# A change to a kernel

A Trainium2 kernel in raw Bass. Each change is traced through the code before it is run; then its result is given, and at the end why.

## The inputs

From the reference program:

~~~python
kernel_name = 'mk_adj_resnorm_d2_adj_r2_d1f286'
~~~

The reference program's inputs, by name, type and shape:

~~~text
x: float32 [128, 64, 256]
adj: bool [128, 64, 64]
L0_gnn_Wq: float32 [256, 256]
L0_gnn_bq: float32 [256]
L0_gnn_Wk: float32 [256, 256]
L0_gnn_bk: float32 [256]
L0_gnn_Wv: float32 [256, 256]
L0_gnn_bv: float32 [256]
L0_gnn_Wo: float32 [256, 256]
L0_gnn_bo: float32 [256]
L1_gnn_W: float32 [4, 256, 256]
L1_gnn_bW: float32 [4, 256]
L1_gnn_attn: float32 [4, 256, 256]
L1_gnn_A_w: float32 [256, 1024]
L1_gnn_fc_w: float32 [256, 256]
L1_gnn_g1_w: float32 [256, 256]
L1_gnn_g2_w: float32 [256, 256]
L1_gnn_gbias: float32 [256]
~~~

## The kernel

This version passes the check below. Parts that the changes do not touch are left out, as marked.

~~~python
import numpy as np
import concourse.bass as bass
from concourse import mybir
from contextlib import ExitStack
F32 = mybir.dt.float32
F32R = mybir.dt.float32r
BF16 = mybir.dt.bfloat16
U8 = mybir.dt.uint8
ACT = mybir.ActivationFunctionType
ALU = mybir.AluOpType
AX = mybir.AxisListType
GRAPHS, S, D = 128, 64, 256
P = 128
HEADS, HD = 8, 32
H2 = 4
NG = 8
NP = NG // 2
TOK = NG * S
GROUPS = GRAPHS // NG
DC = D // P
JB = HEADS // 2
KC = H2 * DC
SCALE = float(1.0 / np.sqrt(HD))
NEG = 1.0e9
EPS = 1e-5
BANKS = 4
SCORES_FROM = 1
EXP_AFTER = (4, 5, 7)
SETUP = 22
A_BANK = {"q0": 0, "q1": 1, "k0": 2, "k1": 3, "score0": 0, "score1": 1, "score2": 2, "score3": 3, "v0": 0,
          "probT0": 1, "probT1": 2, "probT2": 3, "probT3": 0, "v1": 1, "attn00": 2, "attn01": 3, "attn10": 0, "attn11": 1,
          "y0": 2, "y1": 3, "hT0": 0, "hT1": 1}
B_BANK = {"T0": 2, "T1": 3, "T2": 0, "T3": 1, "T4": 2, "T5": 3, "T6": 0, "T7": 1, "hf0": 2,
          "adj0": 3, "adj1": 0, "U000": 1, "U001": 2, "U010": 3, "U011": 0, "U100": 1, "U101": 2, "U110": 3, "U111": 0,
          "hf1": 1,
          "cat0": 2, "cat1": 3, "cat2": 0, "cat3": 1, "cat4": 2, "cat5": 3, "cat6": 0, "cat7": 1,
          "ha0": 2, "ha1": 3, "z0": 0, "z1": 1, "R0": 0, "R1": 1}
BANK_OF = {"A": A_BANK, "B": B_BANK}
U_TILES = [(q2, c, b) for q2 in range(2) for c in range(DC) for b in range(2)]
def stage_kernel(nc, x, xT, adjS, adjT, masks, eye, wq, bq, wk, bk, wv, bv, wo, bo,
                 Wn, attn, AwT, fcn, g1T, g2T, gb, out):
    ctx = ExitStack()
    with ctx:
        def sem(name):
            return ctx.enter_context(nc.semaphore(name))
# ... lines 46 to 62 left out
        Wq, Wk, Wv, Wo = (pair(n, [P, DC, D]) for n in ("wq", "wk", "wv", "wo"))
        Wt = pair("wt", [P, DC, H2 * D])
        G = pair("g", [P, DC, H2 * D])
# ... lines 66 to 68 left out
        bias_q, bias_k, bias_v = (sb(n, [P, DC]) for n in ("bias_q", "bias_k", "bias_v"))
        bo_all = sb("bo_all", [P, D])
        ident = sb("ident", [P, P])
        mask_static = sb("mask_static", [P, JB - 1, S], BF16)
        eye2 = sb("eye2", [P, S])
        half = sb("half", [P, NP])
        x_hi, x_lo = pair("x", [P, DC, TOK])
        r_q, r_S, r_PT = region(4096), region(8192), region(8192)
        qT = at("qT", [P, DC, TOK], F32, r_q)
        Abuf = at("Abuf", [P, NP, H2, S], F32, r_q)
        kT = sb("kT", [P, DC, TOK])
# ... lines 80 to 101 left out
        adjS_u8 = sb("adjS_u8", [P, NG, S], U8)
        adj_or = sb("adj_or", [P, NG, S], BF16)
        adjT_u8 = sb("adjT_u8", [P, NP, S], U8)
        mx = sb("mx", [P, JB, NG])
        den = sb("den", [P, JB, NG])
# ... lines 107 to 109 left out
        W_nat = at("W_nat", [P, DC * H2, D + 1], F32, r_cat)
        attn_nat = at("attn_nat", [P, DC, H2, D], F32, r_cat + 8256)
        M1 = at("M1", [P, DC, H2, D], F32, r_cat + 16448)
# ... lines 113 to 116 left out
        raw_q, raw_k, raw_v, raw_o = (at(n, [P, DC, D], F32, r_U + 2048 * i)
                                      for i, n in enumerate(("raw_q", "raw_k", "raw_v", "raw_o")))
        raw_A = at("raw_A", [P, KC, D], F32, r_U + 8192)
        raw_g2 = at("raw_g2", [P, DC, D], F32, r_U + 16384)
        raw_m = at("raw_m", [P, JB - 1, S], F32, r_U + 18432)
        w_sum = at("w_sum", [P, DC * H2], F32, r_U + 19200)
        w_off = at("w_off", [P, DC * H2], F32, r_U + 19232)
# ... lines 124 to 127 left out
        BANK = {"A": bankA, "B": bankB}
        fullA, takenA, fullB, takenB = ([sem(f"{n}{b}") for b in range(BANKS)]
                                        for n in ("fullA", "takenA", "fullB", "takenB"))
# ... lines 131 to 138 stand in the diff
        sum_W, off_W, W_ready, sum_fc, fc_ready = (
            sem(n) for n in ("sum_W", "off_W", "W_ready", "sum_fc", "fc_ready"))
        set_full, set_read, set_hi, ff_hi, ff_ready = (
            sem(n) for n in ("set_full", "set_read", "set_hi", "ff_hi", "ff_ready"))
        x_hi_ready, x_ready, or_ready, mask_ready, xb_ready = (
            sem(n) for n in ("x_hi_ready", "x_ready", "or_ready", "mask_ready", "xb_ready"))
        max_ready, shifted, exp_ready, sum_ready, den_ready, probs_ready = (
            sem(n) for n in ("max_ready", "shifted", "exp_ready", "sum_ready", "den_ready", "probs_ready"))
        at_hi_ready, stats1_ready, mv1_ready, root1, from1_ready, h_ready, hT_hi_ready, hT_ready = (
            sem(n) for n in ("at_hi_ready", "stats1_ready", "mv1_ready", "root1", "from1_ready",
                             "h_ready", "hT_hi_ready", "hT_ready"))
        tanh_ready, A_ready, U_hi_ready, cat_hi_ready, haT_hi_ready, haT_ready, gate_tanh = (
            sem(n) for n in ("tanh_ready", "A_ready", "U_hi_ready", "cat_hi_ready", "haT_hi_ready",
                             "haT_ready", "gate_tanh"))
        e_ready, resT_ready, res_ready, stats2_ready, mv2_ready, root2, rstd2_ready, out_ready = (
            sem(n) for n in ("e_ready", "resT_ready", "res_ready", "stats2_ready", "mv2_ready", "root2",
                             "rstd2_ready", "out_ready"))
        passed = sem("passed")
# ... lines 157 to 164 left out
        def claim(pe, which, name, g):
            b, count = before(which, name, g)
            if not isinstance(count, int) or count > 0:
                pe.wait_ge(TAKEN[which][b], count)
            return BANK[which][b]
        def filled(ins, which, name):
            ins.then_inc(FULL[which][BANK_OF[which][name]], 1)
        def await_tile(eng, which, name, g):
            b, count = before(which, name, g)
            eng.wait_ge(FULL[which][b], count + 1)
            return BANK[which][b]
        def take(ins, which, name):
            ins.then_inc(TAKEN[which][BANK_OF[which][name]], 1)
# ... lines 178 to 180 left out
        def later(g):
            return not isinstance(g, int) or g > 0
        def whole(eng, turn):
            turn(0, None, True)
            turn(1, 0, True)
            with eng.Fori(2, GROUPS - 1) as i:
# ... lines 187 to 193 stand in the diff
            return t.rearrange("p (q b n) -> p b q n", q=NP, b=2)
        def of_graph(t, c, b):
            return even_first(t[:, c, :])[:, b, :, :]
# ... lines 197 to 200 left out
        def _(sp):
            def load(dst, src, s):
                sp.dma_start(dst, src).then_inc(s, 16)
            def xT_load(g):
                load(x_raw[:], xT[bass.ds(g, 1)].rearrange("o p c t -> (o p) c t"), xT_in)
            def adjS_load(g):
                for half_ in range(2):
                    load(adjS_u8[half_ * S:half_ * S + S], adjS[bass.ds(g, 1)].rearrange("o s b t -> (o s) b t"), adjS_in)
            def x_load(g):
                load(y[:], x[bass.ds(g, 1)].rearrange("o p t d -> t (o p) d"), x_in)
# ... lines 211 to 225 stand in the diff
                load(dst[:], src.to_broadcast([P, D]), rows_in)
            load(fc_nat[:], fcn, gate_in)
            load(g1_raw[:], g1T, gate_in)
            load(raw_A[:], AwT, late_in)
            load(raw_g2[:], g2T, late_in)
            def adjT_load(g):
                if later(g):
                    sp.wait_ge(A_ready, g * 2)
                    carried(sp)
                load(adjT_u8[:], adjT[bass.ds(g, 1)].rearrange("o m p n -> (o m) p n"), adjT_in)
            def next_loads(g):
                for c in range(DC):
                    for b in range(2):
                        await_taken(sp, "A", f"attn{c}{b}", g - 1)
# ... lines 240 to 243 left out
                adjS_load(g)
# ... lines 245 to 252 left out
            def turn(A, B, more):
                if B is not None:
                    adjT_load(B)
                    if later(B):
# ... lines 257 to 264 left out
        def _(pe):
# ... lines 266 to 269 left out
            def dense(out, terms, first=True, last=True):
                for n, (a, b, asel, bsel) in enumerate(terms):
                    ins = product(out, a, b, asel, bsel, first and n == 0, last and n == len(terms) - 1)
                return ins
            def set_bank(n):
# ... lines 275 to 293 stand in the diff
                        ins = pe.matmul(bank[:, 0:D], M1[:, pc, hh, dc * P:dc * P + P],
                                        W_nat[:, pc * H2 + hh, 0:D], start=pc == 0, stop=pc == DC - 1)
                    ins.then_inc(set_full, 1)
            def W_transposed():
                for n in range(4):
                    dc, two = n // 2, n % 2
                    bank = set_bank(16 + n)
                    for i in range(4):
                        hh, oc = 2 * two + i // DC, i % DC
                        ins = pe.transpose(bank[:, i * P:i * P + P], W_nat[:, oc * H2 + hh, dc * P:dc * P + P], ident[:])
                    ins.then_inc(set_full, 1)
            def gate_weights():
                pe.wait_ge(fc_ready, 1)
                pe.wait_ge(gate_in, 16 * 2)
                bank = set_bank(20)
                for dc in range(DC):
                    for oc in range(DC):
                        ins = pe.transpose(bank[:, dc * D + oc * P:dc * D + oc * P + P],
                                           fc_nat[:, oc, dc * P:dc * P + P], ident[:])
                ins.then_inc(set_full, 1)
                bank = set_bank(21)
                for dc in range(DC):
                    for oc in range(DC):
# ... lines 317 to 332 stand in the diff
                bank = claim(pe, "A", f"v{t2}", g)
                for q in range(2):
                    p = 2 * t2 + q
                    ins = dense(bank[:, q * D:q * D + D], [
                        ((x_hi, x_lo), Wv, lambda t, k=k: tile_cols(t[:, k, :], p), lambda t, k=k: t[:, k, :])
                        for k in range(DC)])
                filled(ins, "A", f"v{t2}")
            def scores(g, banks, graphs):
# ... lines 341 to 343 left out
                if 0 in graphs:
                    for j in banks:
                        claim(pe, "A", f"score{j}", g)
                for b in graphs:
                    for c in range(DC):
                        for j in banks:
                            rows = slice(HD * j, HD * j + HD)
                            ins = pe.matmul(bank_of("A", f"score{j}")[c * S:c * S + S, b * S:b * S + S],
                                            qT[rows, c, b * S:b * S + S], kT[rows, c, b * S:b * S + S],
                                            start=True, stop=True)
# ... lines 354 to 359 stand in the diff
                    for p in range(NP):
                        ins = pe.transpose(bank[:, p * P:p * P + P], tile_cols(probs[:, j, :], p), ident[:])
                    filled(ins, "A", f"probT{j}")
            def attention(g):
                for n in ("probT1", "probT2", "probT3", "v1"):
                    await_taken(pe, "A", n, g)
                for c in range(DC):
                    for b in range(2):
                        claim(pe, "A", f"attn{c}{b}", g)
                    carried(pe)
                    for p in range(NP):
                        for j in range(JB):
                            for b in range(2):
                                ins = pe.matmul(bank_of("A", f"attn{c}{b}")[HD * j:HD * j + HD, p * S:p * S + S],
                                                v[b * S:b * S + S, p, c * P + HD * j:c * P + HD * j + HD],
                                                PT[b * S:b * S + S, j, p, c * S:c * S + S], start=True, stop=True)
                                if p == NP - 1 and j == JB - 1:
                                    filled(ins, "A", f"attn{c}{b}")
            def project(g):
                if not later(g):
                    pe.wait_ge(weights_ready, 4)
                for c in range(DC):
                    for b in range(2):
                        await_taken(pe, "A", f"attn{c}{b}", g)
                for t2 in range(2):
                    bank = claim(pe, "A", f"y{t2}", g)
                    for q in range(2):
                        p = 2 * t2 + q
                        ins = dense(bank[:, q * D:q * D + D], [
                            ((at_hi, at_lo), Wo, lambda t, k=k: tile_cols(t[:, k, :], p), lambda t, k=k: t[:, k, :])
                            for k in range(DC)])
                    filled(ins, "A", f"y{t2}")
            def h_T(g):
                pe.wait_ge(h_ready, g * NP + NP)
                for c in range(DC):
                    bank = claim(pe, "A", f"hT{c}", g)
                    for p in range(NP):
                        ins = pe.transpose(tile_cols(bank[:], p), h[:, p, c * P:c * P + P], ident[:])
                    filled(ins, "A", f"hT{c}")
            def T_tile(g, n):
# ... lines 400 to 407 stand in the diff
                filled(dense(bank[:], [
# ... lines 409 to 414 stand in the diff
                    for k in range(DC)]), "B", f"hf{c}")
            def adj_scores(g):
                for n in range(KC - BANKS, KC):
                    await_taken(pe, "B", f"T{n}", g)
                pe.wait_ge(hT_ready, g + 1)
                for q2 in range(2):
                    bank = claim(pe, "B", f"adj{q2}", g)
                    for q in range(2):
                        for k in range(DC):
                            for b in range(2):
                                first = (2 * (2 * q2 + q) + b) * S
                                ins = pe.matmul(
                                    bank[b * S:b * S + S, q * D:q * D + D].rearrange("p (h n) -> p h n", h=H2),
                                    hT[:, k, first:first + S], T[:, k, :, first:first + S], start=k == 0, stop=k == DC - 1)
                    filled(ins, "B", f"adj{q2}")
            def gathered(g, q2):
                pe.wait_ge(A_ready, g * 2 + (q2 + 1))
                for c in range(DC):
                    for b in range(2):
                        claim(pe, "B", f"U{q2}{c}{b}", g)
                    carried(pe)
                    for q in range(2):
                        for b in range(2):
                            p, rows = 2 * q2 + q, slice(b * S, b * S + S)
                            bank = bank_of("B", f"U{q2}{c}{b}")[:].rearrange("p (h q n) -> p h q n", h=H2, q=2)
                            ins = pe.matmul(bank[:, :, q, :], h[rows, p, c * P:c * P + P], Abuf[rows, p, :, :],
                                            start=True, stop=True)
                            if q == 1:
                                filled(ins, "B", f"U{q2}{c}{b}")
            def heads_out(g, ns):
                if 0 in ns:
                    for q2, c, b in U_TILES[-BANKS:]:
                        await_taken(pe, "B", f"U{q2}{c}{b}", g)
                for n in ns:
                    bank = claim(pe, "B", f"cat{n}", g)
                    filled(dense(bank[:], [
# ... lines 451 to 456 stand in the diff
                        if c == 0:
                            await_taken(pe, "B", f"cat{k}", g)
                        ins = product(bank[:], Aw, (cat_hi, cat_lo), lambda t: t[:, k, c * P:c * P + P],
                                      lambda t: t[:, k, :], k == 0, k == KC - 1)
                    filled(ins, "B", f"ha{c}")
            def gate_h(g):
                for c in range(DC):
                    bank = claim(pe, "B", f"z{c}", g)
                    dense(bank[:], [
# ... lines 466 to 468 left out
            def gate_a(g):
                pe.wait_ge(haT_ready, g * DC + DC)
                for c in range(DC):
                    filled(dense(bank_of("B", f"z{c}")[:], [
                        (G2, (haT_hi, haT_lo), lambda t, k=k: t[:, k, c * P:c * P + P], lambda t, k=k: t[:, k, :])
                        for k in range(DC)], first=False), "B", f"z{c}")
            def res_T(g):
                pe.wait_ge(resT_ready, g * DC + DC)
                for q2 in range(2):
                    bank = claim(pe, "B", f"R{q2}", g)
                    for q in range(2):
                        for c in range(DC):
                            ins = pe.transpose(bank[:, q * D + c * P:q * D + c * P + P],
                                               tile_cols(rT[:, c, :], 2 * q2 + q), ident[:])
# ... lines 483 to 502 stand in the diff
                    if A is not None and 0 <= n - SCORES_FROM < 4:
                        two, part = (n - SCORES_FROM) // 2 * 2, (n - SCORES_FROM) % 2 * (NG // 2)
# ... lines 505 to 508 left out
                if A is not None:
                    values(A, 0)
                gathered(B, 1)
                if A is not None:
                    probs_T(A, range(JB))
                    values(A, 1)
                h_fc(B, 1)
                if A is not None:
                    attention(A)
# ... lines 518 to 521 left out
                h_a(B)
                gate_h(B)
                if A is not None:
# ... lines 525 to 531 stand in the diff
        def _(act):
            def x_split(g):
                act.wait_ge(xT_in, g * 16 + 16)
                act.activation(x_hi[:], x_raw[:], ACT.Copy).then_inc(x_hi_ready, 1)
            def early():
                for n, (w, raw) in enumerate(((Wq, raw_q), (Wk, raw_k), (Wv, raw_v))):
                    act.wait_ge(early_in[n], 16)
# ... lines 539 to 560 stand in the diff
            def W_high():
                for n in range(4):
                    dc, two = n // 2, n % 2
                    act.wait_ge(set_full, 16 + n + 1)
                    act.activation(Wt[0][:, dc, two * 2 * D:two * 2 * D + 2 * D], bankB[n][:], ACT.Copy).then_inc(set_hi, 1)
            def gate_high():
                act.wait_ge(set_full, 21)
# ... lines 568 to 579 stand in the diff
            def exps(g, j):
                act.wait_ge(shifted, g * JB + (j + 1))
                act.activation(probs[:, j, :], probs[:, j, :], ACT.Exp, scale=SCALE).then_inc(exp_ready, 1)
            def probs_T(g, js):
                for j in js:
                    bank = await_tile(act, "A", f"probT{j}", g)
                    take(act.activation(PT[:, j, :, :], bank[:].rearrange("p (q s) -> p q s", q=NP), ACT.Copy),
                         "A", f"probT{j}")
            def attention(g):
                for c in range(DC):
                    for b in range(2):
                        bank = await_tile(act, "A", f"attn{c}{b}", g)
                        act.activation(of_graph(at_hi, c, b), bank[:, 0:D].rearrange("p (q s) -> p q s", q=NP), ACT.Identity,
                                       bias=bias_v[:, c:c + 1]).then_inc(at_hi_ready, 1)
            def h_T(g):
                for c in range(DC):
                    bank = await_tile(act, "A", f"hT{c}", g)
                    act.activation(hT_hi[:, c, :], bank[:], ACT.Copy).then_inc(hT_hi_ready, 1)
            def T_out(g, n):
                bank = await_tile(act, "B", f"T{n}", g)
                take(act.activation(T[:, n % DC, n // DC, :], bank[:], ACT.Copy), "B", f"T{n}")
            def h_fc(g, c):
                bank = await_tile(act, "B", f"hf{c}", g)
                take(act.activation(hf[:, c, :], bank[:], ACT.Copy), "B", f"hf{c}")
            def adj_tanh(g):
                for q2 in range(2):
                    bank = await_tile(act, "B", f"adj{q2}", g)
                    ins = act.activation(Abuf[:, 2 * q2:2 * q2 + 2, :, :],
                                         bank[:].rearrange("p (q h n) -> p q h n", q=2, h=H2), ACT.Tanh)
                    take(ins, "B", f"adj{q2}")
            def U_high(g, q2):
                if q2 == 0 and later(g):
                    act.wait_ge(stored, g * 16)
                    carried(act)
                for c in range(DC):
                    for b in range(2):
                        bank = await_tile(act, "B", f"U{q2}{c}{b}", g)
                        first = b * D + q2 * P
                        act.activation(U_hi[:, c, :, first:first + P], bank[:].rearrange("p (h t) -> p h t", h=H2),
                                       ACT.Copy).then_inc(U_hi_ready, 1)
            def cat_high(g, ns):
                for n in ns:
                    bank = await_tile(act, "B", f"cat{n}", g)
                    act.activation(cat_hi[:, n, :], bank[:], ACT.Relu).then_inc(cat_hi_ready, 1)
            def h_a(g):
                for c in range(DC):
                    bank = await_tile(act, "B", f"ha{c}", g)
                    act.activation(haT_hi[:, c, :], bank[:], ACT.Copy).then_inc(haT_hi_ready, 1)
            def gate(g):
                for c in range(DC):
                    bank = await_tile(act, "B", f"z{c}", g)
                    ins = act.activation(th[:, c, :], bank[:], ACT.Tanh, scale=0.5)
                    take(ins, "B", f"z{c}")
            def res_out(g):
                if later(g):
                    act.wait_ge(stored, g * 16)
                    carried(act)
                for q2 in range(2):
                    bank = await_tile(act, "B", f"R{q2}", g)
                    take(act.activation(res[:, 2 * q2:2 * q2 + 2, :], pairs_of(bank), ACT.Copy), "B", f"R{q2}")
# ... lines 640 to 660 stand in the diff
                    if A is not None and n in EXP_AFTER:
                        exps(A, EXP_AFTER.index(n))
                h_fc(B, 0)
                if A is not None:
                    exps(A, JB - 1)
                adj_tanh(B)
                U_high(B, 0)
                if A is not None:
                    values(A, 0)
                U_high(B, 1)
                if A is not None:
                    probs_T(A, range(JB))
                    values(A, 1)
                h_fc(B, 1)
                if A is not None:
                    attention(A)
# ... lines 677 to 679 left out
                cat_high(B, range(KC // 2, KC))
                h_a(B)
                if A is not None:
# ... lines 683 to 689 stand in the diff
        def _(dve):
            def low(out, bank, hi, bias=0.0, op=ALU.add):
                return dve.scalar_tensor_tensor(out=out, in0=bank, scalar=bias, in1=hi.bitcast(F32), op0=op,
# ... lines 693 to 699 stand in the diff
            def early_low(n, w, raw):
                dve.wait_ge(early_hi, n + 1)
                dve.tensor_tensor(w[1][:], raw[:], w[0][:].bitcast(F32), ALU.subtract).then_inc(weights_ready, 1)
            def early():
                early_low(0, Wq, raw_q)
# ... lines 705 to 712 stand in the diff
                dve.wait_ge(sum_W, 1)
                dve.tensor_tensor(w_off[:], W_nat[:, :, D], w_sum[:], ALU.subtract).then_inc(off_W, 1)
                dve.wait_ge(off_W, 1)
                dve.scalar_tensor_tensor(out=W_nat[:, :, 0:D], in0=w_off[:].unsqueeze(2).to_broadcast([P, DC * H2, D]),
                                         scalar=1.0 / D, in1=W_nat[:, :, 0:D], op0=ALU.mult, op1=ALU.add) \
                   .then_inc(W_ready, 1)
            def shifted_fc():
                dve.wait_ge(gate_in, 16 * 2)
                dve.tensor_reduce(fc_sum[:], fc_nat[:], AX.X, ALU.add).then_inc(sum_fc, 1)
# ... lines 722 to 729 stand in the diff
                    low(lo, bankB[n % BANKS][:, 0:D], hi).then_inc(set_read, 1)
            def W_low():
                for n in range(4):
# ... lines 733 to 735 left out
                    low(lo, bankB[n][:], hi).then_inc(set_read, 1)
            def gate_low():
                hi, lo = (t[:, :, 0:D] for t in FF)
                dve.wait_ge(set_hi, 13)
                low(lo, pairs_of(bankB[0]), hi).then_inc(set_read, 1)
                dve.wait_ge(rows_in, 16 * 2)
                dve.wait_ge(set_full, 22)
                dve.scalar_tensor_tensor(out=ff_sum[:], in0=gb_all[:].unsqueeze(1).to_broadcast([P, DC, D]),
                                         scalar=1.0 / D, in1=pairs_of(bankB[1]), op0=ALU.mult, op1=ALU.add) \
                   .then_inc(set_read, 1)
                dve.wait_ge(ff_hi, 1)
                dve.tensor_tensor(FF[1][:, :, D:2 * D], ff_sum[:], FF[0][:, :, D:2 * D].bitcast(F32), ALU.subtract) \
                   .then_inc(ff_ready, 1)
            def shift(g, j):
                bank = await_tile(dve, "A", f"score{j}", g)
                if j == 0 and not later(g):
                    dve.wait_ge(consts_ready, 2)
                if j == JB - 1:
                    dve.wait_ge(mask_ready, g + 1)
                m = adj_or[:] if j == JB - 1 else mask_static[:, j:j + 1, :].to_broadcast([P, NG, S])
                view = probs[:, j, :].rearrange("p (b t) -> p b t", b=NG)
                take(dve.tensor_tensor(view, bank[:].rearrange("p (b t) -> p b t", b=NG), m, ALU.add),
# ... lines 758 to 760 left out
                dve.wait_ge(max_ready, g * JB + (j + 1))
                dve.tensor_tensor(view, view, mx[:, j, :].unsqueeze(2).to_broadcast([P, NG, S]), ALU.subtract) \
                   .then_inc(shifted, 1)
            def total(g, j):
                dve.wait_ge(exp_ready, g * JB + (j + 1))
                dve.tensor_reduce(den[:, j, :], probs[:, j, :].rearrange("p (b t) -> p b t", b=NG), AX.X,
                                  ALU.add).then_inc(sum_ready, 1)
                dve.wait_ge(sum_ready, g * JB + (j + 1))
# ... lines 769 to 793 left out
            def attention(g):
                for c in range(DC):
                    for b in range(2):
                        bank = bank_of("A", f"attn{c}{b}")[:, 0:D].rearrange("p (q s) -> p q s", q=NP)
                        dve.wait_ge(at_hi_ready, g * 4 + (2 * c + b + 1))
                        take(low(of_graph(at_lo, c, b), bank, of_graph(at_hi, c, b), bias_v[:, c:c + 1]),
                             "A", f"attn{c}{b}")
# ... lines 801 to 804 left out
            def moments(g, src, stats, mv, stats_sem, mv_sem):
                for p in range(NP):
                    dve.bn_stats(stats[:, p, :], src[:, p, :]).then_inc(stats_sem, 1)
# ... lines 808 to 811 left out
            def residual(g):
                dve.wait_ge(xb_ready, g + 1)
                for t2 in range(2):
                    bank = await_tile(dve, "A", f"y{t2}", g)
                    part = y[:, 2 * t2:2 * t2 + 2, :]
                    take(dve.tensor_tensor(part, pairs_of(bank), part, ALU.add), "A", f"y{t2}")
# ... lines 818 to 820 left out
            def new_h(g):
                dve.wait_ge(from1_ready, g + 1)
                for p in range(NP):
                    dve.tensor_scalar(h[:, p, :], y[:, p, :], from1[:, p:p + 1], rstd1[:, p:p + 1], ALU.subtract,
                                      ALU.mult).then_inc(h_ready, 1)
            def h_T(g):
                for c in range(DC):
                    dve.wait_ge(hT_hi_ready, g * DC + (c + 1))
                    take(low(hT_lo[:, c, :], bank_of("A", f"hT{c}")[:], hT_hi[:, c, :]), "A", f"hT{c}")
            def h_a(g, c):
# ... lines 831 to 836 left out
                take(dve.tensor_tensor(new, even_first(hT[:, c, :]), bank[:].rearrange("p (b q n) -> p b q n", b=2, q=NP),
# ... lines 838 to 853 left out
                    dve.tensor_scalar(res[:, p, :], res[:, p, :], mv2[:, p, 0:1], rstd2[:, p:p + 1], ALU.subtract,
                                      ALU.mult).then_inc(out_ready, 1)
            def turn(A, B, more):
# ... lines 857 to 872 stand in the diff
                    norm(B - 1)
                if A is not None:
                    softmax(A)
                masked(B)
                U_low(B)
                if A is not None:
                    attention(A)
# ... lines 880 to 883 left out
                if A is not None:
                    new_h(A)
                cat_low(B, range(KC - 2, KC))
                h_a(B, 0)
                if more:
                    mask(A + 1)
# ... lines 890 to 896 left out
        def _(pool):
            pool.memset(half[:], -0.5).then_inc(consts_ready, 1)
            def x_low(g):
                pool.wait_ge(x_hi_ready, g + 1)
                pool.tensor_tensor(x_lo[:], x_raw[:], x_hi[:].bitcast(F32), ALU.subtract).then_inc(x_ready, 1)
            def mask(g):
                pool.wait_ge(or_ready, g + 1)
                carried(pool)
                pool.tensor_scalar(adj_or[:], adj_or[:], NEG, -NEG, ALU.mult, ALU.add).then_inc(mask_ready, 1)
            def late():
                for n, (w, raw) in enumerate(((Aw, raw_A), (G2, raw_g2))):
                    pool.wait_ge(late_hi, n + 1)
                    pool.tensor_tensor(w[1][:], raw[:], w[0][:].bitcast(F32), ALU.subtract).then_inc(late_ready, 1)
            def hT_whole(g):
                for c in range(DC):
                    await_taken(pool, "A", f"hT{c}", g)
                if later(g):
# ... lines 914 to 925 stand in the diff
                    pool.tensor_tensor(view, view, den[:, j, :].unsqueeze(2).to_broadcast([P, NG, S]), ALU.mult) \
                        .then_inc(probs_ready, 1)
            def root_1(g):
# ... lines 929 to 941 left out
                pool.wait_ge(root2, g + 1)
                pool.tensor_tensor(rstd2[:], rstd2[:], half[:], ALU.pow).then_inc(rstd2_ready, 1)
# ... lines 944 to 953 stand in the diff
                if later(B):
# ... lines 955 to 960 stand in the diff
                    root_1(A)
                if more:
                    mask(A + 1)
# ... lines 964 to 967 left out
def kernel(**inputs):
# ... lines 969 to 974 left out
    def heads_first(w):
        return w.reshape(JB, 2, HD, -1).transpose(1, 0, 2, 3).reshape(D, -1)
    sq = np.arange(S)
    r, f = sq // 8, sq % 8
    dr, df = np.abs(r[:, None] - r[None]), np.abs(f[:, None] - f[None])
    diag = np.eye(S, dtype=bool)
    static = [df == 0, dr == 0, (r[:, None] - f[:, None]) == (r - f)[None], (r[:, None] + f[:, None]) == (r + f)[None],
              ((dr == 2) & (df == 1)) | ((dr == 1) & (df == 2)) | diag, (dr <= 1) & (df <= 1)]
    masks = np.where(np.stack(static), 0.0, -NEG).astype(np.float32)
    masks = masks.reshape(JB - 1, 2, S, S).transpose(1, 2, 0, 3).reshape(P, JB - 1, S)
    W, bW = a["L1_gnn_W"], a["L1_gnn_bW"]
    arrays = {
        "x": x.reshape(GROUPS, NP, P, D),
        "xT": x.reshape(GROUPS, TOK, DC, P).transpose(0, 3, 2, 1),
        "adjS": adj.reshape(GROUPS, NG, S, S).transpose(0, 2, 1, 3),
# ... lines 990 to 1012 left out
~~~

## The check

Each version is built for the chip and then run in the instruction-level simulator with its race detector on. The run must end, and the outputs must be finite and agree with the reference within bounds. A version can fail by a data race, a semaphore race, a deadlock, NaN or inf, wrong values, a read of memory that it has not written, or a refusal by the build. The simulator fills memory that was never written with NaN and refuses most reads of bytes that still belong to an earlier tile. The race detector takes semaphore waits and drains, with what follows from them, as order. Queue order serves between TensorE's matmuls and transposes, except in the row-tile case below; on another engine it does not order a compute instruction's write after an earlier compute instruction's read, whatever the distance. It also counts as data races, when nothing orders them, two engines on one PSUM bank and 32-partition quadrant, reads included; two matmuls from different row tiles of one tiling mode into one bank and quadrant; and two Pool instructions in which different Q7 cores both read or both write the same 16 partitions, the cores being counted from each operand's start partition. A wait on an engine's compute instruction covers its earlier compute instructions. Most reads of SBUF or PSUM bytes last written under another tensor's name are refused, padding included.

## Change 1, to the kernel above

~~~diff
--- before.py
+++ after.py
@@ -131,8 +131,9 @@
         FULL = {"A": fullA, "B": fullB}
         TAKEN = {"A": takenA, "B": takenB}
         early_in = [sem(f"early_in{n}") for n in range(4)]
-        nat_in, attn_in, late_in, const_in, gate_in, rows_in = (
-            sem(n) for n in ("nat_in", "attn_in", "late_in", "const_in", "gate_in", "rows_in"))
+        nat_in, attn_in, late_in, bias_in, mask_in, eye_in, ident_in, gate_in, rows_in = (
+            sem(n) for n in ("nat_in", "attn_in", "late_in", "bias_in", "mask_in", "eye_in", "ident_in", "gate_in",
+                             "rows_in"))
         xT_in, x_in, adjS_in, adjT_in, stored = (sem(n) for n in ("xT_in", "x_in", "adjS_in", "adjT_in", "stored"))
         early_hi, late_hi, weights_ready, late_ready, consts_ready = (
             sem(n) for n in ("early_hi", "late_hi", "weights_ready", "late_ready", "consts_ready"))
@@ -187,7 +188,6 @@
                 turn(i, i - 1, True)
             turn(GROUPS - 1, GROUPS - 2, False)
             turn(None, GROUPS - 1, False)
-        CONSTS = 7
         def tile_cols(t, p):
             return t[:, p * P:p * P + P]
         def even_first(t):
@@ -211,15 +211,17 @@
             load(raw_q[:], wq, early_in[0])
             xT_load(0)
             load(raw_k[:], wk, early_in[1])
-            for dst, src in ((bias_q, bq), (bias_k, bk), (bias_v, bv), (ident, eye)):
-                load(dst[:], src, const_in)
-            load(raw_m[:], masks, const_in)
+            load(bias_q[:], bq, bias_in)
+            load(bias_k[:], bk, bias_in)
+            load(W_nat[:], Wn, nat_in)
+            load(raw_v[:], wv, early_in[2])
+            load(attn_nat[:], attn, attn_in)
+            load(raw_m[:], masks, mask_in)
+            load(bias_v[:], bv, bias_in)
+            adjS_load(0)
             for half_ in range(2):
-                load(eye2[half_ * S:half_ * S + S], eye[0:S, 0:S], const_in)
-            load(raw_v[:], wv, early_in[2])
-            adjS_load(0)
-            load(W_nat[:], Wn, nat_in)
-            load(attn_nat[:], attn, attn_in)
+                load(eye2[half_ * S:half_ * S + S], eye[0:S, 0:S], eye_in)
+            load(ident[:], eye, ident_in)
             load(raw_o[:], wo, early_in[3])
             x_load(0)
             for dst, src in ((bo_all, bo), (gb_all, gb)):
@@ -275,19 +277,21 @@
                 if n >= BANKS:
                     pe.wait_ge(set_read, n - BANKS + 1)
                 return bankB[n % BANKS]
-            def M1_products():
-                pe.wait_ge(W_ready, 1)
-                pe.wait_ge(attn_in, 16)
-                for n in range(H2 * DC):
+            def M1_products(ns):
+                if 0 in ns:
+                    pe.wait_ge(W_ready, 1)
+                    pe.wait_ge(attn_in, 16)
+                for n in ns:
                     hh, pc = n // DC, n % DC
                     bank = set_bank(n)
                     for oc in range(DC):
                         ins = pe.matmul(bank[:, 0:D], attn_nat[:, oc, hh, pc * P:pc * P + P],
                                         W_nat[:, oc * H2 + hh, 0:D], start=oc == 0, stop=oc == DC - 1)
                     ins.then_inc(set_full, 1)
-            def G_products():
-                pe.wait_ge(set_read, H2 * DC)
-                for n in range(H2 * DC):
+            def G_products(ns):
+                if 0 in ns:
+                    pe.wait_ge(set_read, H2 * DC)
+                for n in ns:
                     hh, dc = n // DC, n % DC
                     bank = set_bank(8 + n)
                     for pc in range(DC):
@@ -317,16 +321,23 @@
                         ins = pe.matmul(bank[:, dc * D:dc * D + D], fc_nat[:, oc, dc * P:dc * P + P], g1_raw[:, oc, :],
                                         start=oc == 0, stop=oc == DC - 1)
                 ins.then_inc(set_full, 1)
-            def qk(g):
+            def queries(g):
                 pe.wait_ge(x_ready, g + 1)
-                for i, (n, w) in enumerate((("q", Wq), ("k", Wk))):
-                    if not later(g):
-                        pe.wait_ge(weights_ready, i + 1)
-                    for c in range(DC):
-                        bank = claim(pe, "A", f"{n}{c}", g)
-                        filled(dense(bank[:], [
-                            (w, (x_hi, x_lo), lambda t, k=k: t[:, k, c * P:c * P + P], lambda t, k=k: t[:, k, :])
-                            for k in range(DC)]), "A", f"{n}{c}")
+                if not later(g):
+                    pe.wait_ge(weights_ready, 1)
+                for c in range(DC):
+                    bank = claim(pe, "A", f"q{c}", g)
+                    filled(dense(bank[:], [
+                        (Wq, (x_hi, x_lo), lambda t, k=k: t[:, k, c * P:c * P + P], lambda t, k=k: t[:, k, :])
+                        for k in range(DC)]), "A", f"q{c}")
+            def keys(g):
+                if not later(g):
+                    pe.wait_ge(weights_ready, 2)
+                for c in range(DC):
+                    bank = claim(pe, "A", f"k{c}", g)
+                    filled(dense(bank[:], [
+                        (Wk, (x_hi, x_lo), lambda t, k=k: t[:, k, c * P:c * P + P], lambda t, k=k: t[:, k, :])
+                        for k in range(DC)]), "A", f"k{c}")
             def values(g, t2):
                 if not later(g):
                     pe.wait_ge(weights_ready, 3)
@@ -354,6 +365,8 @@
                             if b == NG - 1 and c == DC - 1:
                                 filled(ins, "A", f"score{j}")
             def probs_T(g, js):
+                if not later(g) and 0 in js:
+                    pe.wait_ge(ident_in, 16)
                 for j in js:
                     pe.wait_ge(probs_ready, g * JB + (j + 1))
                     bank = claim(pe, "A", f"probT{j}", g)
@@ -400,8 +413,6 @@
                 if n == 0:
                     if not later(g):
                         pe.wait_ge(set_read, SETUP)
-                        pe.wait_ge(ff_ready, 1)
-                        pe.wait_ge(late_ready, 2)
                     for c in range(DC):
                         await_taken(pe, "A", f"hT{c}", g)
                 bank = claim(pe, "B", f"T{n}", g)
@@ -409,6 +420,8 @@
                     (G, (hT_hi, hT_lo), lambda t, k=k: t[:, k, n * P:n * P + P], lambda t, k=k: t[:, k, :])
                     for k in range(DC)]), "B", f"T{n}")
             def h_fc(g, c):
+                if c == 0 and not later(g):
+                    pe.wait_ge(ff_ready, 1)
                 bank = claim(pe, "B", f"hf{c}", g)
                 filled(dense(bank[:], [
                     (FF, (hT_hi, hT_lo), lambda t, k=k: t[:, k, c * P:c * P + P], lambda t, k=k: even_first(t[:, k, :]))
@@ -451,6 +464,8 @@
                         (Wt, (U_hi, U_lo), lambda t, k=k: t[:, k, n * P:n * P + P], lambda t, k=k: t[:, k, n // DC, :])
                         for k in range(DC)]), "B", f"cat{n}")
             def h_a(g):
+                if not later(g):
+                    pe.wait_ge(late_ready, 2)
                 for c in range(DC):
                     bank = claim(pe, "B", f"ha{c}", g)
                     for k in range(KC):
@@ -483,20 +498,26 @@
                     filled(ins, "B", f"R{q2}")
             def turn(A, B, more):
                 if B is None:
-                    qk(0)
+                    queries(0)
+                    keys(0)
+                    M1_products(range(2))
                     for two in (0, 2):
                         scores(0, range(two, two + 2), range(NG))
                     values(0, 0)
-                    M1_products()
-                    probs_T(0, range(JB))
+                    M1_products(range(2, H2 * DC))
+                    probs_T(0, range(2))
+                    G_products(range(4))
+                    probs_T(0, range(2, JB))
                     values(0, 1)
+                    G_products(range(4, 5))
                     attention(0)
-                    G_products()
+                    G_products(range(5, H2 * DC))
                     project(0)
                     W_transposed()
                     gate_weights()
+                    queries(1)
                     h_T(0)
-                    qk(1)
+                    keys(1)
                     return
                 for n in range(KC):
                     T_tile(B, n)
@@ -525,7 +546,8 @@
                     h_T(A)
                 gate_a(B)
                 if more:
-                    qk(A + 1)
+                    queries(A + 1)
+                    keys(A + 1)
                 res_T(B)
             whole(pe, turn)
         @block.scalar
@@ -539,22 +561,23 @@
                     act.activation(w[0][:], raw[:], ACT.Copy).then_inc(early_hi, 1)
                     if n == 0:
                         x_split(0)
-                    if n == 1:
-                        act.wait_ge(const_in, 16 * CONSTS)
-                        act.activation(mask_static[:], raw_m[:], ACT.Copy).then_inc(consts_ready, 1)
-            def late():
+            def masks_in():
+                act.wait_ge(mask_in, 16)
+                act.activation(mask_static[:], raw_m[:], ACT.Copy).then_inc(consts_ready, 1)
+            def out_weight():
                 act.wait_ge(early_in[3], 16)
                 act.activation(Wo[0][:], raw_o[:], ACT.Copy).then_inc(early_hi, 1)
+            def late():
                 act.wait_ge(late_in, 16 * 2)
                 for w, raw in ((Aw, raw_A), (G2, raw_g2)):
                     act.activation(w[0][:], raw[:], ACT.Copy).then_inc(late_hi, 1)
-            def M1_copies():
-                for n in range(H2 * DC):
+            def M1_copies(ns):
+                for n in ns:
                     act.wait_ge(set_full, n + 1)
                     act.activation(M1[:, n % DC, n // DC, :], bankB[n % BANKS][:, 0:D], ACT.Copy) \
                        .then_inc(set_read, 1)
-            def G_high():
-                for n in range(H2 * DC):
+            def G_high(ns):
+                for n in ns:
                     hh, dc = n // DC, n % DC
                     act.wait_ge(set_full, 8 + n + 1)
                     act.activation(G[0][:, dc, hh * D:hh * D + D], bankB[n % BANKS][:, 0:D], ACT.Copy).then_inc(set_hi, 1)
@@ -568,12 +591,16 @@
                 act.activation(FF[0][:, :, 0:D], pairs_of(bankB[0]), ACT.Copy).then_inc(set_hi, 1)
                 act.wait_ge(set_read, SETUP)
                 act.activation(FF[0][:, :, D:2 * D], ff_sum[:], ACT.Copy).then_inc(ff_hi, 1)
-            def qk(g):
-                for n, dst, bias in (("q", qT, bias_q), ("k", kT, bias_k)):
-                    for c in range(DC):
-                        bank = await_tile(act, "A", f"{n}{c}", g)
-                        take(act.activation(dst[:, c, :], bank[:], ACT.Identity, bias=bias[:, c:c + 1]),
-                             "A", f"{n}{c}")
+            def queries(g):
+                if not later(g):
+                    act.wait_ge(bias_in, 16 * 3)
+                for c in range(DC):
+                    bank = await_tile(act, "A", f"q{c}", g)
+                    take(act.activation(qT[:, c, :], bank[:], ACT.Identity, bias=bias_q[:, c:c + 1]), "A", f"q{c}")
+            def keys(g):
+                for c in range(DC):
+                    bank = await_tile(act, "A", f"k{c}", g)
+                    take(act.activation(kT[:, c, :], bank[:], ACT.Identity, bias=bias_k[:, c:c + 1]), "A", f"k{c}")
             def values(g, t2):
                 bank = await_tile(act, "A", f"v{t2}", g)
                 take(act.activation(v[:, 2 * t2:2 * t2 + 2, :], pairs_of(bank), ACT.Copy), "A", f"v{t2}")
@@ -640,21 +667,33 @@
             def turn(A, B, more):
                 if B is None:
                     early()
-                    qk(0)
+                    queries(0)
+                    masks_in()
+                    keys(0)
+                    M1_copies(range(2))
+                    exps(0, 0)
                     values(0, 0)
-                    for j in range(JB):
-                        exps(0, j)
-                    M1_copies()
+                    M1_copies(range(2, 3))
+                    exps(0, 1)
+                    M1_copies(range(3, 6))
+                    exps(0, 2)
+                    M1_copies(range(6, H2 * DC))
+                    out_weight()
+                    exps(0, 3)
+                    probs_T(0, range(2))
+                    G_high(range(4))
+                    probs_T(0, range(2, JB))
+                    values(0, 1)
+                    G_high(range(4, 5))
+                    attention(0)
+                    G_high(range(5, H2 * DC))
                     late()
-                    probs_T(0, range(JB))
-                    values(0, 1)
-                    attention(0)
-                    G_high()
                     x_split(1)
                     W_high()
                     gate_high()
+                    queries(1)
                     h_T(0)
-                    qk(1)
+                    keys(1)
                     return
                 for n in range(KC):
                     T_out(B, n)
@@ -683,7 +722,8 @@
                     h_T(A)
                 gate(B)
                 if more:
-                    qk(A + 1)
+                    queries(A + 1)
+                    keys(A + 1)
                 res_out(B)
             whole(act, turn)
         @block.vector
@@ -693,7 +733,7 @@
                                                 op1=ALU.subtract)
             def mask(g):
                 if not later(g):
-                    dve.wait_ge(const_in, 16 * CONSTS)
+                    dve.wait_ge(eye_in, 16 * 2)
                 dve.wait_ge(adjS_in, g * 32 + 32)
                 dve.tensor_tensor(adj_or[:], adjS_u8[:], eye2[:, 0:S].unsqueeze(1).to_broadcast([P, NG, S]),
                                   ALU.max).then_inc(or_ready, 1)
@@ -705,8 +745,6 @@
                 dve.wait_ge(x_hi_ready, 1)
                 dve.tensor_tensor(x_lo[:], x_raw[:], x_hi[:].bitcast(F32), ALU.subtract).then_inc(x_ready, 1)
                 early_low(1, Wk, raw_k)
-                early_low(2, Wv, raw_v)
-                mask(0)
             def shifted_weights():
                 dve.wait_ge(nat_in, 16)
                 dve.tensor_reduce(w_sum[:], W_nat[:, :, 0:D], AX.X, ALU.add).then_inc(sum_W, 1)
@@ -722,8 +760,8 @@
                 dve.wait_ge(sum_fc, 1)
                 dve.scalar_tensor_tensor(out=fc_nat[:], in0=fc_sum[:].unsqueeze(2).to_broadcast([P, DC, D]),
                                          scalar=-1.0 / D, in1=fc_nat[:], op0=ALU.mult, op1=ALU.add).then_inc(fc_ready, 1)
-            def G_low():
-                for n in range(H2 * DC):
+            def G_low(ns):
+                for n in ns:
                     hh, dc = n // DC, n % DC
                     hi, lo = (t[:, dc, hh * D:hh * D + D] for t in G)
                     dve.wait_ge(set_hi, n + 1)
@@ -857,16 +895,20 @@
                 if B is None:
                     early()
                     shifted_weights()
+                    early_low(2, Wv, raw_v)
+                    mask(0)
                     softmax(0)
                     early_low(3, Wo, raw_o)
+                    G_low(range(1))
                     shifted_fc()
+                    G_low(range(1, 5))
                     attention(0)
-                    G_low()
+                    G_low(range(5, H2 * DC))
                     residual(0)
                     W_low()
+                    new_h(0)
                     gate_low()
                     mask(1)
-                    new_h(0)
                     h_T(0)
                     return
                 if later(B):
@@ -914,12 +956,13 @@
                     await_taken(pool, "B", "ha1", g - 1)
                     carried(pool)
                 pool.tensor_tensor(hT[:], hT_hi[:].bitcast(F32), hT_lo[:].bitcast(F32), ALU.add).then_inc(hT_ready, 1)
-            def probs_scaled(g):
+            def x_and_bias(g):
                 if not later(g):
                     pool.wait_ge(rows_in, 16 * 2)
                 pool.wait_ge(x_in, g * 16 + 16)
                 pool.tensor_tensor(y[:], y[:], bo_all[:, 0:D].unsqueeze(1).to_broadcast([P, NP, D]), ALU.add) \
                     .then_inc(xb_ready, 1)
+            def probs_scaled(g):
                 for j in range(JB):
                     pool.wait_ge(den_ready, g * JB + (j + 1))
                     view = probs[:, j, :].rearrange("p (b t) -> p b t", b=NG)
@@ -944,10 +987,11 @@
             def turn(A, B, more):
                 if B is None:
                     mask(0)
+                    x_and_bias(0)
                     probs_scaled(0)
-                    late()
                     x_low(1)
                     root_1(0)
+                    late()
                     mask(1)
                     hT_whole(0)
                     return
@@ -955,6 +999,7 @@
                     root_2(B - 1)
                 if A is not None:
                     probs_scaled(A)
+                    x_and_bias(A)
                 if more:
                     x_low(A + 1)
                 if A is not None:
~~~

### Trace

**Step 1. Hunks in order.**
- Semaphores: `const_in` becomes `bias_in`, `mask_in`, `eye_in` and `ident_in`; `CONSTS` goes.
- SP: loads are reordered and mapped to those semaphores (bias three loads, mask one, eye2 two, ident one).
- PE: `M1_products` and `G_products` take ranges; `qk` splits into `queries` (A banks 0, 1) and `keys` (A banks 2, 3); `probs_T` waits on `ident_in`; the `ff_ready` and `late_ready` waits move from `T_tile` to `h_fc` and `h_a`.
- PE setup turn: products are interleaved, and `queries(1)` now stands before `h_T(0)`. The steady turn calls `queries(A + 1)` then `keys(A + 1)`.
- ACT: the same split, plus `masks_in` and `out_weight`; `queries(1)` stands before `h_T(0)` here also.
- DVE: `mask` waits on `eye_in`; `early_low(2)` and `mask(0)` move; `G_low` takes ranges; `new_h(0)` moves before `gate_low`.
- Pool: `x_and_bias` separates from `probs_scaled`; `late` moves after `root_1`.

**Step 2. Do the split load semaphores cover every reader?** Each DMA adds 16. ACT `queries(0)` waits `bias_in, 16 * 3`, all three bias loads, so `bias_k` and `bias_v` are covered for later ACT reads. `masks_in` waits 16 for the single mask load. DVE `mask(0)` waits `eye_in, 16 * 2`, the two halves of eye2. DVE `attention` reads `bias_v` after `at_hi_ready`, an ACT increment made after that bias wait. The first PE use of `ident` is `probs_T(0, range(2))`, where `0 in js` gives `pe.wait_ge(ident_in, 16)`. All transposes come later on PE. `consts_ready` still reaches 2 from the Pool memset and the mask copy.

**Step 3. Weight counters.** DVE increments `weights_ready` in the order Wq, Wk, Wv, Wo, so 1, 2, 3, 4 keep their meaning. `early_hi` rises q, k, v in `early()`, then o in `out_weight()`. DVE's `early_low(3)` follows `softmax(0)`; ACT reaches `out_weight` before `exps(0, 3)`, so neither blocks the other.

**Step 4. Set-up banks, B side.** `set_bank(n)` waits `set_read >= n - 3` for n from 4. PE issues M1 products 0 and 1, then scores, v0, then 2 to 7. ACT copies 0 and 1 before `exps(0, 0)`, 2 before `exps(0, 1)`, 3 to 5 before `exps(0, 2)`, and 6 and 7 before `out_weight`. Product 4 needs copy 0; product 7 needs copy 3. Every copy depends on a PE product that does not need a later ACT step.

G product 0 is set bank 8: `G_products` waits `set_read` 8, all M1 copies. G products 0 to 3 use banks 0 to 3; G product 4 is set number 12 and needs `set_read` 9. That is `G_low(range(1))`, placed on DVE before `shifted_fc`, with `set_hi` 1 from ACT `G_high(range(4))`. PE fills G0 to G3 after transposing probT0 and probT1, and ACT takes those two before `G_high`. No cycle shows. G5 needs `set_read` 10, from `G_low(range(1, 5))`, before DVE `attention(0)`. This part closes.

**Step 5. Do `new_h(0)` and Pool's new order hold?** `new_h` waits `from1_ready`, which depends on the path through `root_1(0)` on Pool. Pool reaches that after `x_low(1)`, which waits `x_hi_ready` 2 from ACT `x_split(1)`. That follows ACT `late()`, which needs `late_in` loads only. ACT is not waiting for `late_ready`. PE's `W_transposed` and `gate_weights` need `set_read` up to 18, supplied by `W_low` ahead of `new_h(0)`. `x_and_bias(0)` waits for loads and precedes the scaling; `residual` still waits `xb_ready`. The left-out part of the SP block gives the exact gate on `xT_load(1)`; nothing printed ties it to `h_T`.

**Step 6. `queries(1)` before `h_T(0)`: what does the claim of q0 wait for?** The table maps A bank 0 to q0, score0, v0, probT3, attn10, hT0: six tiles per group. Bank 1 holds q1, score1, probT0, v1, attn11, hT1: also six.

`claim` does `pe.wait_ge(TAKEN[which][b], count)` with `count` from `before(which, name, g)`. The body of `before` is left out. Its use is visible: `await_tile` waits FULL for `count + 1`, so `count` is the number of tiles that went earlier through that bank. For g = 0 the q0 claim is 0, score0 is 1, v0 is 2, probT3 is 3, attn10 is 4, hT0 is 5. For q0 of group 1 it is 6.

Can it be lower than 6? The unchanged helper served an order of `h_T(0)` and then `qk(1)`; there q0 of group 1 had to follow hT0's release in bank 0. The steady turn still issues `h_T(A)` ahead of `queries(A + 1)`, which has the same count rule. The diff does not touch `A_BANK` or `before`. A count of 5 would also clash with hT0's own claim at 5 and FULL at 6.

**Step 7. Run the set-up tail.** PE: `project(0)`, `W_transposed()`, `gate_weights()`, then `queries(1)`. `x_ready` 2 arrives from Pool. The claim of q0 waits `takenA[0] >= 6`. The takes made so far are q0, score0, v0 and probT3 by their ACT or DVE readers, and attn10 by DVE `attention(0)`: five. The sixth is `take(low(hT_lo[:, c, :], bank_of("A", f"hT{c}")[:], ...), "A", f"hT{c}")` in DVE `h_T(0)`.

That instruction waits `hT_hi_ready` 1, raised by ACT `h_T(0)` after `await_tile(act, "A", "hT0", 0)`, that is FULL A0 of 6. FULL 6 needs one more fill of that bank, and in PE's own program the fill of `queries(1)` stands behind the blocked claim and that of PE `h_T(0)` after `queries(1)`. TensorE's queue starts matmuls in program order and may pull ahead only weight loads, as the Trainium skill's TensorE page says; a blocked wait cannot be bypassed by the later transposes.

**Step 8. Does ACT offer another way out?** ACT runs `gate_high()`, then `queries(1)`, which waits FULL A0 of 7. It stands ahead of ACT `h_T(0)`, so ACT blocks too. PE waits on DVE, DVE on ACT, and ACT on PE. No other engine increments `takenA[0]`. The cycle is closed on every schedule.

**Step 9. Remaining places.** The moved `ff_ready` and `late_ready` waits precede FF's use in `h_fc` and Aw's and G2's uses in `h_a` and later, since PE passes `h_a(B)` before `gate_a`. These lie past the stall.

**Step 10. Weighing.** Nothing printed before the tail shows a race or an unwritten read. The stall at the q0 claim of group 1 is certain given the count of six, and it comes in the set-up turn. The only unseen piece is the body of `before`, whose count its callers pin down. The forecast is a deadlock.

Verdict before the run: it deadlocks (chance of passing: 4 in 100).

### Result

The version deadlocked.

~~~text
DeadlockException: Deadlock detected!
simulate(): machine quiescent with 53 timeline(s) still parked — deadlock:
  core 0 I-175: parked on SemWait { wait: SyncWait { sync_type: semaphore, id: 106, ant_name: Some("takenA2"), wait_mode: sem_ge_imm, wait_value: Some(9), wait_reg: None }, receive_overhead_ns: 0 }
  core 0 I-2725: parked on SemWait { wait: SyncWait { sync_type: semaphore, id: 100, ant_name: Some("fullA0"), wait_mode: sem_ge_imm, wait_value: Some(7), wait_reg: None }, receive_overhead_ns: 8 }
  core 0 I-3356: parked on SemWait { wait: SyncWait { sync_type: semaphore, id: 166, ant_name: Some("hT_hi_ready"), wait_mode: sem_ge_imm, wait_value: Some(1), wait_reg: None }, receive_overhead_ns: 7 }
[cut]
~~~

## Trying a fix

Steps 6 to 8 found this fault: the parked waits `fullA0` 7 and `hT_hi_ready` 1 are its ACT and DVE links, while PE's link is in the cut part. Both `queries(1)` calls must follow `h_T(0)`; moving one leaves the other blocking.

~~~diff
--- before.py
+++ after.py
@@ -516,6 +516,6 @@
                     W_transposed()
                     gate_weights()
+                    h_T(0)
                     queries(1)
-                    h_T(0)
                     keys(1)
                     return
@@ -692,6 +692,6 @@
                     W_high()
                     gate_high()
+                    h_T(0)
                     queries(1)
-                    h_T(0)
                     keys(1)
                     return
~~~

PE now raises `fullA0` to 6 before it claims q0 of group 1, ACT raises `hT_hi_ready`, and DVE's take brings `takenA0` to 6. Both engines keep one order, as in the steady turn, and no count changes. The other reordered loads, copies and moved waits stay; a race in the later groups or in a left-out region overlap could have been hidden, but the printed waits appear to cover their readers. Chance of passing: 85 in 100.

The patched version passed the check.

The run confirms that both set-up turns now finish and that the steady turns pass; it was not run on a chip. The patch cures the fault, but gives up the change's placing of `queries(1)` ahead of `h_T(0)`. "Both `queries(1)` calls must follow `h_T(0)`" holds because `A_BANK` puts hT0 and hT1 in the banks of q0 and q1; that table, with both moved to banks 2 and 3, is another place to mend.

## Why change 1 failed

The rule comes from the code: engine programs run in order, and a claim waits for the takes of all earlier tiles of its bank, so issue order has to follow the bank's count order on the engine that fills and on an engine that reads both tiles. Before the change, `h_T(0)` ahead of `qk(1)` protected the same table. A chip would hang too: the Trainium skill's hang page names unsatisfiable semaphore waits as a cause.

The trace in hindsight. Steps 6 to 8 decided it, and they hold. Step 6 rested on the left-out body of `before`, inferred from its callers; the printed 7 on `fullA0` settles that inference. Step 5 left the unseen gate on `xT_load(1)` open; ACT standing at group 1's q0, after `x_split(1)`, shows that the load arrived. Steps 2 to 5 and 9 judged the rest of the change safe, and the patched version, which keeps that rest, passed.

To carry over. When a tile's producer and consumer are moved ahead of another tile on in-order engines, check that the bank table's cumulative order matches the new issue order; here q0 of group 1 overtook hT0, which precedes it in bank 0.
